# A change to a kernel

A Trainium2 kernel in raw Bass. Each change is traced through the code before it is run; then its result is given, and at the end why.

## The inputs

From the reference program:

~~~python
kernel_name = 'mk_adaln_ffn_d1_seqx_r2_3c370b'
_drawn_inputs = setup_inputs
def setup_inputs(seed: int=0):
    np.random.seed(seed)
    _w = jnp.asarray
    def _rec_inputs():
        import jax
        import jax.numpy as jnp
        _rk = jax.random.key(seed)
        x = -0.0003929 + 0.9999 * jax.random.normal(jax.random.fold_in(_rk, 1), (128, 128, 512), jnp.float32)
        _lenS = 128 - jax.random.randint(jax.random.fold_in(_rk, 7), (128,), 0, max(1, 128 // 4) + 1, jnp.int32)
        _lenS2 = 128 - jax.random.randint(jax.random.fold_in(_rk, 8), (128,), 0, max(1, 128 // 4) + 1, jnp.int32)
        itok_B_0_63 = jax.random.randint(jax.random.fold_in(_rk, 11), (128,), 0, 64, jnp.int32)
        return (x, itok_B_0_63)
    x, itok_B_0_63 = _rec_inputs()
    def _L0_cond_setup():
        import jax, jax.numpy as jnp
        import numpy as np
        NUM_CATEGORIES = 64
        INPUT_DIM = 512
        HIDDEN_DIM = 512
        B = 128
        S = 64
        key = jax.random.key(seed)
        kx, kc, kw = jax.random.split(key, 3)
        x = jax.random.normal(kx, (B, S, INPUT_DIM), dtype=jnp.float32)
        cat_ids = jax.random.randint(kc, (B,), 0, NUM_CATEGORIES, dtype=jnp.int32)
        W = 0.02 * jax.random.normal(kw, (NUM_CATEGORIES, INPUT_DIM, HIDDEN_DIM), dtype=jnp.float32)
        b = jnp.zeros((NUM_CATEGORIES, HIDDEN_DIM), dtype=jnp.float32)
        return {'x': x, 'cat_ids': cat_ids, 'W': W, 'b': b}
    _L0_cond_all = _L0_cond_setup()
    _L0_cond_in = {k: v for k, v in _L0_cond_all.items() if k in ('W', 'b')}
    del _L0_cond_all
    def _L0_ffn_setup():
        import jax, jax.numpy as jnp
        import numpy as np
        EPS = 1e-08
        key = jax.random.key(seed)
        kx, kw = jax.random.split(key)
        x = jax.random.normal(kx, (8, 2048, 512), dtype=jnp.float32)
        weight = jax.random.normal(kw, (512, 512), dtype=jnp.float32) * (1.0 / np.sqrt(512))
        return {'x': x, 'weight': weight}
    _L0_ffn_all = _L0_ffn_setup()
    _L0_ffn_in = {k: v for k, v in _L0_ffn_all.items() if k in ('weight',)}
    del _L0_ffn_all
    return {'x': x, 'itok_B_0_63': itok_B_0_63, 'L0_cond_W': _L0_cond_in['W'], 'L0_cond_b': _L0_cond_in['b'], 'L0_ffn_weight': _L0_ffn_in['weight']}
def setup_inputs(seed=0):
    import zlib
    import numpy as np
    out = dict(_drawn_inputs(seed))
    spreads = {'L0_cond_b': (0.0, 0.1)}
    factors = {}
    for name, (base, spread) in spreads.items():
        noise = np.random.default_rng([zlib.crc32(name.encode()), seed]).standard_normal(out[name].shape)
        drawn = base * np.exp(spread * noise) if base else spread * noise
        out[name] = jnp.asarray(drawn.astype(out[name].dtype))
    for name, factor in factors.items():
        out[name] = (out[name] * factor).astype(out[name].dtype)
    return out
~~~

## The kernel

This version passes the check below.

~~~python
import concourse.bass as bass
from concourse import mybir
from contextlib import ExitStack
F32 = mybir.dt.float32
F32R = mybir.dt.float32r
BF16 = mybir.dt.bfloat16
I32 = mybir.dt.int32
I8 = mybir.dt.int8
ALU = mybir.AluOpType
ACT = mybir.ActivationFunctionType
AX = mybir.AxisListType
P = 128
EPS = 1e-8
LEVELS = 127.0
NEW, W_OFFSET, RAW_OFFSET, CATEGORY, XT_ELEMENT, ROWS_ELEMENT, COLUMNS = 0, 1, 2, 3, 4, 5, 8
SEED_OFFSET, HI_NEW, HI_OFFSET, HI_RAW, HI_OUT, HI_COLUMNS = 0, 1, 2, 3, 4, 8
CAT_COLUMNS = 4
def adaln_ffn(nc, x, x_t, itok, cond_wb, ffn_t, out):
    B, S, D = x.shape
    C, _, W_ROW = cond_wb.shape
    O, KD = D, D // P
    KH = ffn_t.shape[1] // O
    H, W_FREE = KH * P, KD * KH * P
    assert B == P and S == P and W_ROW == W_FREE + H
    U = 8
    W_RING, XT_RING, Q_RING, STAT_RING = 4, 4, 4, 4
    COND_BANKS, PS_RING = 4, 2
    LO_AHEAD, HI_AHEAD, W_AHEAD, XT_AHEAD, ROWS_AHEAD = 3, 4, 6, 5, 1
    X_AHEAD, SEED_AHEAD, T_BEHIND, Y_BEHIND, STORE_BEHIND, SCALES_FROM = 2, 3, 2, 3, 4, 3
    PIECES = 2
    PIECE = W_FREE // PIECES
    BUSY, BUSY_BEHIND = 20, 4
    ctx = ExitStack()
    with ctx:
        def sb(name, shape, dt=F32):
            return ctx.enter_context(nc.sbuf_tensor("sb_" + name, shape, dt))
        def sem(name):
            return ctx.enter_context(nc.semaphore(name))
        w_raw = sb("w_raw", [P, W_RING * W_ROW])
        w_hi = sb("w_hi", [P, W_RING * W_FREE], F32R)
        w_lo = sb("w_lo", [P, W_RING * W_FREE], F32R)
        x_rows = sb("x_rows", [P, U, D])
        xT_raw = sb("xT_raw", [P, XT_RING, D])
        xT_hi = sb("xT_hi", [P, XT_RING, D], F32R)
        xT_lo = sb("xT_lo", [P, XT_RING, D], F32R)
        a_rounded = sb("a_rounded", [P, Q_RING, H], I8)
        aT = sb("aT", [P, Q_RING, H], BF16)
        absmax = sb("absmax", [P, U])
        a_step = sb("a_step", [P, STAT_RING])
        a_inv = sb("a_inv", [P, STAT_RING])
        y_scale = sb("y_scale", [P, U])
        ident = sb("ident", [P, P])
        ones = sb("ones", [P, P])
        zeros = sb("zeros", [P, H], BF16)
        free_index = sb("free_index", [P, P])
        part_index = sb("part_index", [P, 1])
        cats_i = sb("cats_i", [1, B], I32)
        cats_bf = sb("cats_bf", [1, B], BF16)
        ones_bf = sb("ones_bf", [1, P], BF16)
        cat_col_i = sb("cat_col_i", [P, 1], I32)
        cat_col = sb("cat_col", [P, 1])
        key_row = sb("key_row", [P, B])
        key_col = sb("key_col", [P, 1])
        key_below = sb("key_below", [P, B])
        key_base = sb("key_base", [P, B])
        key_ahead = sb("key_ahead", [P, B])
        key_own = sb("key_own", [P, B])
        cat_below = sb("cat_below", [P, B])
        cat_start = sb("cat_start", [P, 1])
        first_cat = sb("first_cat", [1, 1], I32)
        next_key = sb("next_key", [1, 1], I32)
        next_element = sb("next_element", [1, 1], I32)
        n_below = sb("n_below", [P, 1])
        rank = sb("rank", [P, 1])
        is_first = sb("is_first", [P, 1], BF16)
        later_cat = sb("later_cat", [P, B], BF16)
        place = sb("place", [P, B], BF16)
        cat_col_bf = sb("cat_col_bf", [P, 1], BF16)
        part_index_bf = sb("part_index_bf", [P, 1], BF16)
        n_cats_below = sb("n_cats_below", [P, 1], I32)
        slots = sb("slots", [P, 1], I32)
        w_offset_col = sb("w_offset_col", [P, 1], BF16)
        raw_offset_col = sb("raw_offset_col", [P, 1], BF16)
        table = sb("table", [1, B + W_AHEAD, COLUMNS], I32)
        act_table = sb("act_table", [1, B + HI_AHEAD + STORE_BEHIND, HI_COLUMNS], I32)
        ffn_raw = sb("ffn_raw", [P, KH * O])
        ffn_abs = sb("ffn_abs", [P, KH * O], BF16)
        ffn_sum = sb("ffn_sum", [P, 1])
        w_scale = sb("w_scale", [P, 1])
        w_step = sb("w_step", [P, 1])
        half_up = sb("half_up", [P, 1])
        half_down = sb("half_down", [P, 1])
        ffn_minus = sb("ffn_minus", [P, KH * O], BF16)
        ffnT = sb("ffnT", [P, KH, O], BF16)
        marks = sb("marks", [P, 1])
        def ps(name, dt=F32, n=512):
            return ctx.enter_context(nc.psum_tensor("ps_" + name, [P, n], dt))
        cond_ps = [ps(f"cond{n}") for n in range(COND_BANKS)]
        y_ps = [ps(f"y{n}") for n in range(PS_RING)]
        aT_ps = [ps(f"aT{n}") for n in range(PS_RING)]
        last_halves = (cond_ps[2], cond_ps[0])
        def y_bank(step, n):
            return cond_ps[1] if type(step) is int and step == B - 2 else y_ps[n % PS_RING]
        cats_loaded = sem("cats_loaded")
        cat_col_loaded = sem("cat_col_loaded")
        ffn_loaded = sem("ffn_loaded")
        w0_loaded = [sem(f"w0_loaded{k}") for k in range(KD)]
        bias0_loaded = sem("bias0_loaded")
        xT_loaded = [sem(f"xT_loaded{n}") for n in range(XT_RING)]
        rows_loaded = [sem(f"rows_loaded{n}") for n in range(U)]
        w_loaded = [sem(f"w_loaded{n}") for n in range(U)]
        w_half_loaded = [sem(f"w_half_loaded{n}") for n in range(U)]
        stored = [sem(f"stored{n}") for n in range(U)]
        consts_done = sem("consts_done")
        start_dve = sem("start_dve")
        cats_there = sem("cats_there")
        cats_spread = sem("cats_spread")
        first_there = sem("first_there")
        next_there = sem("next_there")
        firsts_there = sem("firsts_there")
        bias0_added = sem("bias0_added")
        w0_lo_pool_done = sem("w0_lo_pool_done")
        placed = sem("placed")
        offsets_there = sem("offsets_there")
        ffn_summed = sem("ffn_summed")
        ffn_sum_mm_done = sem("ffn_sum_mm_done")
        ffn_scaled = sem("ffn_scaled")
        ffn_minus_done = sem("ffn_minus_done")
        ffn_ternary = sem("ffn_ternary")
        table_done = sem("table_done")
        act_table_done = sem("act_table_done")
        elements_done = sem("elements_done")
        counts_mm_done = sem("counts_mm_done")
        elements_mm_done = sem("elements_mm_done")
        table_mm_done = sem("table_mm_done")
        banks_opened = sem("banks_opened")
        w0_hi_done = sem("w0_hi_done")
        w0_lo_done = sem("w0_lo_done")
        x_taken = sem("x_taken")
        absmax_taken = sem("absmax_taken")
        x_hi_done = sem("x_hi_done")
        x_lo_done = sem("x_lo_done")
        w_hi_done = sem("w_hi_done")
        w_lo_done = sem("w_lo_done")
        raw_freed = sem("raw_freed")
        bias_seeded = sem("bias_seeded")
        cond_mm_done = sem("cond_mm_done")
        absmax_done = sem("absmax_done")
        a_step_done = sem("a_step_done")
        a_inv_done = sem("a_inv_done")
        y_scale_done = sem("y_scale_done")
        a_rounded_done = sem("a_rounded_done")
        aT_done = sem("aT_done")
        aT_moved = sem("aT_moved")
        aT_moved_by_dve = sem("aT_moved_by_dve")
        y_mm_done = sem("y_mm_done")
        y_done = sem("y_done")
        block = ctx.enter_context(nc.Block())
        def row_of(eng, step, first, n):
            _, values = nc.values_load_multi_w_load_instructions(
                table[0:1, bass.ds(step, 1), first:first + n].rearrange("a s c -> a (s c)"),
                engines=[eng.engine], skip_runtime_bounds_check_because=
                "the table's entries are clamped or ranks among 128 when it is computed")
            return values
        def bounded(eng, value, most):
            return nc.s_assert_within(value, 0, most, skip_runtime_bounds_check_because=
                                      "the table's entries are clamped categories, ranks and slots")
        def w_slot(eng, step):
            new, offset = row_of(eng, step, NEW, 2)
            return bounded(eng, new, 1), bounded(eng, offset, (W_RING - 1) * W_FREE)
        def w_raw_slot(eng, step):
            new, offset, raw = row_of(eng, step, NEW, 3)
            return (bounded(eng, new, 1), bounded(eng, offset, (W_RING - 1) * W_FREE),
                    bounded(eng, raw, (W_RING - 1) * W_ROW))
        def over_steps(eng, body):
            for u in range(U):
                body(0, u, True, False)
            with eng.Fori(1, B // U - 1) as group:
                r0 = eng.snap(group * U)
                for u in range(U):
                    body(r0, u, False, False)
            for u in range(U):
                body(B - U, u, False, True)
        def xT_landed(step, n):
            return (step - n) * (16 // XT_RING) + 16
        def rows_landed(step, n):
            return (step - n) * (16 // U) + 16
        def w_landed(step, n):
            return (step - n) * (16 // U) + (0 if n == 0 else 16)
        def parts_of_aT(n):
            packed = aT_ps[n % PS_RING][:, 0:P].bitcast(I8)
            return (aT[:, n % Q_RING, :].rearrange("p (k s) -> p k s", k=KH),
                    packed.rearrange("p (s k) -> p k s", k=KH))
        @block.sync
        def _(sp):
            sp.dma_start(cats_i[:, :], itok.rearrange("(a b) -> a b", a=1)).then_inc(cats_loaded, 16)
            sp.dma_start(xT_raw[:, 0, :], x_t[0, :, :]).then_inc(xT_loaded[0], 16)
            sp.dma_start(cat_col_i[:, :], itok.rearrange("(p a) -> p a", a=1)).then_inc(cat_col_loaded, 16)
            def load_xT(element, n):
                sp.dma_start(xT_raw[:, n, :],
                             x_t[bass.ds(element, 1), :, :].rearrange("a p f -> (a p) f")).then_inc(xT_loaded[n], 16)
            def load_rows(element, n):
                sp.dma_start(x_rows[:, n, :],
                             x[bass.ds(element, 1), :, :].rearrange("a s d -> (a s) d")).then_inc(rows_loaded[n], 16)
            def load_w(new, _, raw, category, n, freed):
                new = bounded(sp, new, 1)
                raw = bounded(sp, raw, (W_RING - 1) * W_ROW)
                category = bounded(sp, category, C - 1)
                with sp.If(new > 0):
                    if freed is not None:
                        sp.wait_ge(w_lo_done, freed * PIECES)
                        sp.sem_inc(raw_freed, 1)
                        sp.wait_ge(bias_seeded, freed)
                    sp.dma_start(w_raw[:, bass.ds(raw, PIECE)],
                                 cond_wb[bass.ds(category, 1), :, 0:PIECE].rearrange("c p f -> (c p) f"),
                                 ).then_inc(w_half_loaded[n], 16)
                    sp.dma_start(w_raw[:, bass.ds(raw + PIECE, W_ROW - PIECE)],
                                 cond_wb[bass.ds(category, 1), :, PIECE:W_ROW].rearrange("c p f -> (c p) f"),
                                 ).then_inc(w_loaded[n], 16)
                with sp.Else():
                    sp.sem_inc(w_half_loaded[n], 16)
                    sp.sem_inc(w_loaded[n], 16)
            sp.wait_ge(first_there, 1)
            _, (category,) = nc.values_load_multi_w_load_instructions(
                first_cat[0:1, 0:1], engines=[sp.engine], skip_runtime_bounds_check_because="a clamped category")
            category = bounded(sp, category, C - 1)
            for k in range(KD):
                sp.dma_start(w_raw[:, k * H:(k + 1) * H],
                             cond_wb[bass.ds(category, 1), :, k * H:(k + 1) * H].rearrange("c p f -> (c p) f"),
                             ).then_inc(w0_loaded[k], 16)
            sp.dma_start(w_raw[:, W_FREE:W_ROW],
                         cond_wb[bass.ds(category, 1), :, W_FREE:W_ROW].rearrange("c p f -> (c p) f")).then_inc(bias0_loaded, 16)
            sp.wait_ge(next_there, 1)
            _, (element,) = nc.values_load_multi_w_load_instructions(
                next_element[0:1, 0:1], engines=[sp.engine], skip_runtime_bounds_check_because="an element among 128")
            load_xT(bounded(sp, element, B - 1), 1)
            sp.dma_start(ffn_raw[:, :], ffn_t[:, :]).then_inc(ffn_loaded, 16)
            def xT_of(row):
                (element,) = row_of(sp, row, XT_ELEMENT, 1)
                return bounded(sp, element, B - 1)
            sp.wait_ge(elements_done, 3)
            for step in range(2, XT_RING + 1):
                if step == XT_RING:
                    sp.wait_ge(x_lo_done, 1)
                load_xT(xT_of(step + W_AHEAD - XT_AHEAD), step % XT_RING)
            sp.wait_ge(table_done, 1)
            for step in range(1, W_RING):
                load_w(*row_of(sp, step, NEW, 4), step, None)
            for step in range(W_RING, W_AHEAD):
                row = row_of(sp, step, NEW, XT_ELEMENT + 1)
                if step == W_RING:
                    sp.wait_ge(w0_lo_done, KD // 2)
                    sp.wait_ge(w0_lo_pool_done, KD // 2)
                    sp.wait_ge(bias0_added, 1)
                load_w(*row[0:4], step, None if step == W_RING else step - W_RING)
                ahead = step - W_AHEAD + XT_AHEAD
                if ahead > XT_RING:
                    sp.wait_ge(x_lo_done, ahead - XT_RING + 1)
                    load_xT(bounded(sp, row[XT_ELEMENT], B - 1), ahead % XT_RING)
            sp.dma_start(x_rows[:, 0, :], x[0, :, :]).then_inc(rows_loaded[0], 16)
            def body(r0, u, first, last):
                r = r0 + u
                row = row_of(sp, r + W_AHEAD, NEW, ROWS_ELEMENT + 1)
                if not last or u + XT_AHEAD < U:
                    sp.wait_ge(x_lo_done, r + XT_AHEAD - XT_RING + 1)
                    load_xT(bounded(sp, row[XT_ELEMENT], B - 1), (u + XT_AHEAD) % XT_RING)
                if not last or u + ROWS_AHEAD < U:
                    n = (u + ROWS_AHEAD) % U
                    if not first or u + ROWS_AHEAD >= U:
                        sp.wait_ge(stored[n], rows_landed(r + ROWS_AHEAD - U, n))
                    load_rows(bounded(sp, row[ROWS_ELEMENT], B - 1), n)
                if not last or u + W_AHEAD < U:
                    load_w(*row[0:4], (u + W_AHEAD) % U, r + W_AHEAD - W_RING)
            over_steps(sp, body)
            elements = []
            for step in range(B - STORE_BEHIND, B):
                _, (element,) = nc.values_load_multi_w_load_instructions(
                    act_table[0:1, step + HI_AHEAD + STORE_BEHIND:step + HI_AHEAD + STORE_BEHIND + 1,
                              HI_OUT:HI_OUT + 1].rearrange("a s c -> a (s c)"),
                    engines=[sp.engine], skip_runtime_bounds_check_because="an element among 128")
                elements.append(bounded(sp, element, B - 1))
            for step in range(B - STORE_BEHIND, B):
                element = elements[step - B + STORE_BEHIND]
                end = O // 2 if step == B - 1 else O
                sp.wait_ge(y_done, step + 1)
                sp.dma_start(out[bass.ds(element, 1), :, 0:end].rearrange("a s o -> (a s) o"),
                             x_rows[:, step % U, 0:end]).then_inc(stored[step % U], 16)
            for n in range(U):
                sp.wait_ge(stored[n], 16 * (B // U) + (16 if n == U - 1 else 0))
        @block.gpsimd
        def _(pool):
            pool.memset(ones_bf[:, :], 1.0).then_inc(consts_done, 1)
            pool.memset(zeros[:, :], 0.0).then_inc(consts_done, 1)
            pool.iota(free_index[:, :], [[1, P]], base=0, channel_multiplier=0,
                      allow_small_or_imprecise_dtypes=True).then_inc(consts_done, 1)
            pool.iota(part_index[:, :], [[1, 1]], base=0, channel_multiplier=1,
                      allow_small_or_imprecise_dtypes=True).then_inc(consts_done, 1)
            pool.memset(ident[:, :], 1.0).then_inc(consts_done, 1)
            pool.wait_ge(consts_done, 5)
            pool.affine_select(out=ident[:, :], in_=ident[:, :], compare_op=ALU.is_equal, fill=0.0,
                               base=0, pattern=[[-1, P]], channel_multiplier=1).then_inc(consts_done, 1)
            pool.memset(table[:, :, :], 0).then_inc(consts_done, 1)
            pool.memset(act_table[:, :, :], 0).then_inc(consts_done, 1)
            pool.memset(ones[:, :], 1.0).then_inc(consts_done, 1)
            def split_x_high(step, n):
                m = n % XT_RING
                pool.wait_ge(xT_loaded[m], xT_landed(step, m))
                pool.sem_inc(x_taken, 1)
                pool.tensor_copy(xT_hi[:, m, :], xT_raw[:, m, :]).then_inc(x_hi_done, 1)
            def split_x_low(step, n):
                m = n % XT_RING
                pool.wait_ge(x_hi_done, step + 1)
                pool.tensor_tensor(xT_lo[:, m, :], xT_raw[:, m, :], xT_hi[:, m, :].bitcast(F32),
                                   ALU.subtract).then_inc(x_lo_done, 1)
            split_x_high(0, 0)
            split_x_low(0, 0)
            for k in range(0, KD, 2):
                pool.wait_ge(w0_hi_done, k + 1)
                pool.tensor_tensor(w_lo[:, k * H:(k + 1) * H], w_raw[:, k * H:(k + 1) * H],
                                   w_hi[:, k * H:(k + 1) * H].bitcast(F32), ALU.subtract).then_inc(w0_lo_pool_done, 1)
            for step in range(1, X_AHEAD):
                split_x_high(step, step)
                split_x_low(step, step)
            split_x_high(X_AHEAD, X_AHEAD)
            def scale_of(step, n):
                pool.wait_ge(absmax_done, step + 1)
                pool.sem_inc(absmax_taken, 1)
                pool.tensor_scalar(y_scale[:, n:n + 1], absmax[:, n:n + 1], EPS, w_step[:, 0:1],
                                   ALU.add, ALU.mult).then_inc(y_scale_done, 1)
            def body(r0, u, first, last):
                r = r0 + u
                pool.wait_ge(cond_mm_done, r + 1)
                if not last or u + X_AHEAD < U:
                    split_x_low(r + X_AHEAD, (u + X_AHEAD) % U)
                if first and u == SCALES_FROM:
                    pool.wait_ge(ffn_scaled, 1)
                    for step in range(SCALES_FROM):
                        scale_of(step, step)
                if not first or u >= SCALES_FROM:
                    scale_of(r, u)
                if not last or u + X_AHEAD + 1 < U:
                    split_x_high(r + X_AHEAD + 1, (u + X_AHEAD + 1) % U)
            over_steps(pool, body)
        @block.scalar
        def _(act):
            def act_row(step):
                _, (seeded, new, offset, raw, element) = nc.values_load_multi_w_load_instructions(
                    act_table[0:1, bass.ds(step, 1), 0:HI_OUT + 1].rearrange("a s c -> a (s c)"),
                    engines=[act.engine], skip_runtime_bounds_check_because=
                    "the table's entries are flags, places in rings, and elements among 128, when it is computed")
                return (bounded(act, seeded, (W_RING - 1) * W_ROW), bounded(act, new, 1),
                        bounded(act, offset, (W_RING - 1) * W_FREE), bounded(act, raw, (W_RING - 1) * W_ROW),
                        bounded(act, element, B - 1))
            def seed(raw, n):
                act.activation(cond_ps[n % COND_BANKS][:, :], w_raw[:, bass.ds(raw + W_FREE, H)],
                               ACT.Copy).then_inc(bias_seeded, 1)
            def split_high(new, offset, raw, step, n):
                with act.If(new > 0):
                    for piece in range(PIECES):
                        act.wait_ge((w_half_loaded[n], w_loaded[n])[piece], w_landed(step, n))
                        at = offset + piece * PIECE
                        act.activation(w_hi[:, bass.ds(at, PIECE)], w_raw[:, bass.ds(raw + piece * PIECE, PIECE)],
                                       ACT.Copy).then_inc(w_hi_done, 1)
                with act.Else():
                    if type(step) is not int or step > 1:
                        act.wait_ge(w_hi_done, (step - 1) * PIECES)
                    act.sem_inc(w_hi_done, PIECES)
            act.wait_ge(consts_done, 2)
            act.activation(marks[:, 0:1], zeros[:, 0:1], ACT.Abs)
            def w0_high(k):
                act.wait_ge(w0_loaded[k], 16)
                act.activation(w_hi[:, k * H:(k + 1) * H], w_raw[:, k * H:(k + 1) * H],
                               ACT.Copy).then_inc(w0_hi_done, 1)
            for k in range(KD):
                w0_high(k)
            act.wait_ge(consts_done, 8)
            act.wait_ge(elements_mm_done, 1)
            for column, behind in ((XT_ELEMENT, W_AHEAD - XT_AHEAD), (ROWS_ELEMENT, W_AHEAD - ROWS_AHEAD)):
                act.activation(table[:, behind:behind + B, column], y_ps[1][0:1, 0:B],
                               ACT.Copy).then_inc(elements_done, 1)
            act.activation(act_table[:, HI_AHEAD + STORE_BEHIND:HI_AHEAD + STORE_BEHIND + B, HI_OUT], y_ps[1][0:1, 0:B],
                           ACT.Copy).then_inc(elements_done, 1)
            act.wait_ge(table_done, 1)
            for step in range(1, SEED_AHEAD):
                (seeded,) = row_of(act, step, RAW_OFFSET, 1)
                seeded = bounded(act, seeded, (W_RING - 1) * W_ROW)
                act.wait_ge(w_loaded[step], 16)
                if step == 1:
                    act.wait_ge(banks_opened, COND_BANKS - 2)
                    act.wait_ge(bias0_loaded, 16)
                seed(seeded, step)
            act.wait_ge(ffn_loaded, 16)
            act.activation(ffn_abs[:, :], ffn_raw[:, :], ACT.Abs,
                           accum_out=ffn_sum[:, 0:1]).then_inc(ffn_summed, 1)
            act.activation(act_table[:, HI_AHEAD - SEED_AHEAD:HI_AHEAD - SEED_AHEAD + B, SEED_OFFSET], table[:, 0:B, RAW_OFFSET],
                           ACT.Copy).then_inc(act_table_done, 1)
            act.activation(act_table[:, 0:B, HI_NEW:HI_RAW + 1], table[:, 0:B, NEW:RAW_OFFSET + 1],
                           ACT.Copy).then_inc(act_table_done, 1)
            act.wait_ge(act_table_done, 2)
            def round_off(step, n):
                act.wait_ge(a_inv_done, step + 1)
                act.activation(a_rounded[:, n % Q_RING, :], cond_ps[n % COND_BANKS][:, :], ACT.Copy,
                               scale=a_inv[:, n % STAT_RING:n % STAT_RING + 1]).then_inc(a_rounded_done, 1)
            for step in range(1, HI_AHEAD):
                _, new, offset, raw, _ = act_row(step)
                split_high(new, offset, raw, step, step)
                if step == 1:
                    round_off(0, 0)
            def store(element, step, n):
                act.wait_ge(y_done, step + 1)
                act.dma_start(out[bass.ds(element, 1), :, :].rearrange("a s o -> (a s) o"),
                              x_rows[:, n, :]).then_inc(stored[n], 16)
            def move(step, n, first):
                act.wait_ge(aT_done, step + 1)
                if not first or n >= Q_RING:
                    act.wait_ge(y_mm_done, step - Q_RING + 1)
                act.activation(*parts_of_aT(n), ACT.Copy).then_inc(aT_moved, 1)
            def body(r0, u, first, last):
                r = r0 + u
                seeded, new, offset, raw, element = act_row(r + HI_AHEAD)
                if not last or u + SEED_AHEAD < U:
                    n = (u + SEED_AHEAD) % U
                    act.wait_ge(w_loaded[n], w_landed(r + SEED_AHEAD, n))
                    if first and u + SEED_AHEAD == COND_BANKS - 1:
                        act.wait_ge(banks_opened, COND_BANKS - 1)
                    if not first or u + SEED_AHEAD >= COND_BANKS:
                        act.wait_ge(a_rounded_done, r + SEED_AHEAD - COND_BANKS + 1)
                    seed(seeded, n)
                if first and u == 0:
                    round_off(1, 1)
                    move(0, 0, True)
                elif first and u == T_BEHIND:
                    move(1, 1, True)
                elif not first or u > T_BEHIND + 1:
                    move(r - T_BEHIND, (u - T_BEHIND) % U, first)
                if not first or u >= Q_RING:
                    act.wait_ge(aT_done, r - Q_RING + 1)
                if not first or u > 1:
                    round_off(r, u)
                if not first or u >= STORE_BEHIND:
                    store(element, r - STORE_BEHIND, (u - STORE_BEHIND) % U)
                if last and u == U - 1:
                    act.wait_ge(aT_done, B)
                    act.wait_ge(y_mm_done, B - Q_RING)
                    act.activation(*parts_of_aT(U - 1), ACT.Copy).then_inc(aT_moved, 1)
                if not last or u + HI_AHEAD < U:
                    split_high(new, offset, raw, r + HI_AHEAD, (u + HI_AHEAD) % U)
            over_steps(act, body)
            (_, _, _, _, element) = act_row(B - 1 + HI_AHEAD + STORE_BEHIND)
            act.wait_ge(y_done, B + 1)
            act.dma_start(out[bass.ds(element, 1), :, O // 2:O].rearrange("a s o -> (a s) o"),
                          x_rows[:, U - 1, O // 2:O]).then_inc(stored[U - 1], 16)
        @block.vector
        def _(dve):
            begun = [0]
            def begin(instruction):
                begun[0] += 1
                instruction.then_inc(start_dve, 1)
            def done():
                dve.wait_ge(start_dve, begun[0])
            dve.wait_ge(cats_loaded, 16)
            dve.tensor_scalar(first_cat[:, :], cats_i[:, 0:1], 0.0, float(C - 1), ALU.max, ALU.min).then_inc(first_there, 1)
            dve.tensor_scalar(cats_bf[:, :], cats_i[:, :], 0.0, float(C - 1), ALU.max, ALU.min).then_inc(cats_there, 1)
            cat_row = aT_ps[0][:, 0:B]
            dve.wait_ge(cats_spread, 1)
            dve.wait_ge(consts_done, 6)
            begin(dve.scalar_tensor_tensor(key_base[:, :], cat_row[:, :], float(B), free_index[:, :], ALU.mult, ALU.add))
            begin(dve.tensor_scalar(key_ahead[:, :], cat_row[:, :], cat_row[:, 0:1], -float(2 * C * B), ALU.is_equal, ALU.mult))
            done()
            begin(dve.tensor_tensor(key_row[:, :], key_base[:, :], key_ahead[:, :], ALU.add))
            done()
            begin(dve.tensor_reduce(next_key[:, :], key_row[0:1, 1:B], AX.X, ALU.min))
            begin(dve.scalar_tensor_tensor(key_own[:, :], key_row[:, :], 1.0, ident[:, :], ALU.mult, ALU.mult,
                                           accum_out=key_col[:, 0:1]))
            done()
            dve.tensor_scalar(next_element[:, :], next_key[:, :], B - 1, None, ALU.bitwise_and).then_inc(next_there, 1)
            begin(dve.tensor_copy(part_index_bf[:, :], part_index[:, :]))
            begin(dve.tensor_tensor(cat_start[:, :], key_col[:, :], part_index[:, :], ALU.subtract))
            begin(dve.tensor_scalar(key_below[:, :], key_row[:, :], key_col[:, 0:1], 0.0, ALU.is_lt, ALU.add,
                                    accum_out=rank[:, 0:1]))
            done()
            dve.tensor_scalar(place[:, :], free_index[:, :], rank[:, 0:1], None, ALU.is_equal).then_inc(placed, 1)
            begin(dve.tensor_scalar(cat_below[:, :], key_row[:, :], cat_start[:, 0:1], 0.0, ALU.is_lt, ALU.add,
                                    accum_out=n_below[:, 0:1]))
            begin(dve.tensor_scalar(later_cat[:, :], key_row[:, :], -float(B), cat_start[:, 0:1], ALU.add, ALU.is_ge))
            dve.wait_ge(cat_col_loaded, 16)
            begin(dve.tensor_scalar(cat_col_bf[:, :], cat_col_i[:, :], 0.0, float(C - 1), ALU.max, ALU.min))
            done()
            dve.tensor_tensor(is_first[:, :], rank[:, :], n_below[:, :], ALU.is_equal).then_inc(firsts_there, 1)
            def w0_low(k):
                dve.wait_ge(w0_hi_done, k + 1)
                dve.tensor_tensor(w_lo[:, k * H:(k + 1) * H], w_raw[:, k * H:(k + 1) * H],
                                  w_hi[:, k * H:(k + 1) * H].bitcast(F32), ALU.subtract).then_inc(w0_lo_done, 1)
            w0_low(1)
            dve.wait_ge(counts_mm_done, 1)
            begin(dve.tensor_copy(n_cats_below[:, :], y_ps[0][:, 0:1]))
            done()
            begin(dve.tensor_scalar(slots[:, 0:1], n_cats_below[:, :], W_RING - 1, None, ALU.bitwise_and))
            done()
            begin(dve.tensor_scalar(w_offset_col[:, :], slots[:, 0:1], float(W_FREE), None, ALU.mult))
            begin(dve.tensor_scalar(raw_offset_col[:, :], slots[:, 0:1], float(W_ROW), None, ALU.mult))
            done()
            dve.sem_inc(offsets_there, 1)
            dve.wait_ge(table_mm_done, 1)
            dve.wait_ge(consts_done, 7)
            dve.tensor_copy(table[:, 0:B, 0:CAT_COLUMNS],
                            cond_ps[COND_BANKS - 1][0:1, :].rearrange("a (b c) -> a b c", c=CAT_COLUMNS)).then_inc(table_done, 1)
            w0_low(3)
            def split_low(new, offset, raw, step):
                with dve.If(new > 0):
                    for piece in range(PIECES):
                        at = offset + piece * PIECE
                        dve.wait_ge(w_hi_done, (step - 1) * PIECES + piece + 1)
                        dve.tensor_tensor(w_lo[:, bass.ds(at, PIECE)], w_raw[:, bass.ds(raw + piece * PIECE, PIECE)],
                                          w_hi[:, bass.ds(at, PIECE)].bitcast(F32), ALU.subtract).then_inc(w_lo_done, 1)
                with dve.Else():
                    if type(step) is not int or step > 1:
                        dve.wait_ge(w_lo_done, (step - 1) * PIECES)
                    dve.sem_inc(w_lo_done, PIECES)
            dve.wait_ge(table_done, 1)
            split_low(*w_raw_slot(dve, 1), 1)
            def ternary_begin():
                dve.wait_ge(ffn_sum_mm_done, 1)
                begin(dve.tensor_scalar(w_scale[:, :], y_ps[0][:, 8:9], 1.0 / (O * H), EPS, ALU.mult, ALU.add))
                done()
                begin(dve.tensor_scalar(half_up[:, :], w_scale[:, :], 0.5, None, ALU.mult))
                begin(dve.tensor_scalar(half_down[:, :], w_scale[:, :], -0.5, None, ALU.mult))
                dve.tensor_scalar(w_step[:, :], w_scale[:, :], 1.0 / LEVELS, None, ALU.mult).then_inc(ffn_scaled, 1)
                done()
                dve.tensor_scalar(ffn_minus[:, :], ffn_raw[:, :], half_down[:, 0:1], None,
                                  ALU.is_lt).then_inc(ffn_minus_done, 1)
            def ternary_end():
                dve.wait_ge(ffn_minus_done, 1)
                dve.scalar_tensor_tensor(ffnT[:, :, :].rearrange("p k o -> p (k o)"), ffn_raw[:, :], half_up[:, 0:1],
                                         ffn_minus[:, :], ALU.is_gt, ALU.subtract).then_inc(ffn_ternary, 1)
            def result(step, n):
                dve.wait_ge(y_mm_done, step + 1)
                dve.wait_ge(y_scale_done, step + 1)
                dve.wait_ge(rows_loaded[n], rows_landed(step, n))
                dve.scalar_tensor_tensor(x_rows[:, n, :], y_bank(step, n)[:, :], y_scale[:, n:n + 1],
                                         x_rows[:, n, :], ALU.mult, ALU.add).then_inc(y_done, 1)
            def body(r0, u, first, last):
                r = r0 + u
                s = u % STAT_RING
                if not last and not (first and u == 0) or last and u + LO_AHEAD < U:
                    new, offset, raw = w_raw_slot(dve, r + LO_AHEAD)
                if first and u == 1:
                    ternary_begin()
                dve.wait_ge(cond_mm_done, r + 1)
                if first and u == 0:
                    dve.wait_ge(bias0_loaded, 16)
                    dve.tensor_tensor(cond_ps[0][:, :], cond_ps[0][:, :], w_raw[:, W_FREE:W_ROW], ALU.add).then_inc(bias0_added, 1)
                    dve.wait_ge(bias0_added, 1)
                dve.tensor_reduce(absmax[:, u:u + 1], cond_ps[u % COND_BANKS][:, :], AX.X, ALU.max,
                                  apply_absolute_value=True).then_inc(absmax_done, 1)
                dve.wait_ge(absmax_done, r + 1)
                dve.tensor_scalar(a_step[:, s:s + 1], absmax[:, u:u + 1], EPS, 1.0 / LEVELS,
                                  ALU.add, ALU.mult).then_inc(a_step_done, 1)
                dve.wait_ge(a_step_done, r + 1)
                dve.reciprocal(a_inv[:, s:s + 1], a_step[:, s:s + 1]).then_inc(a_inv_done, 1)
                if first and u == 0:
                    for step in range(2, LO_AHEAD):
                        split_low(*w_raw_slot(dve, step), step)
                    new, offset, raw = w_raw_slot(dve, LO_AHEAD)
                elif first and u == 1:
                    ternary_end()
                elif last and u == U - 1:
                    dve.wait_ge(aT_done, B - 1)
                    dve.wait_ge(y_mm_done, B - 1 - Q_RING)
                    dve.tensor_copy(*parts_of_aT(U - 2)).then_inc(aT_moved_by_dve, 1)
                if not last or u + LO_AHEAD < U:
                    split_low(new, offset, raw, r + LO_AHEAD)
                if not first or u >= Y_BEHIND:
                    result(r - Y_BEHIND, (u - Y_BEHIND) % U)
            over_steps(dve, body)
            for u in range(U - Y_BEHIND, U - 1):
                result(B - U + u, u)
            dve.wait_ge(y_scale_done, B)
            dve.wait_ge(rows_loaded[U - 1], rows_landed(B - 1, U - 1))
            s = U - 1
            for half in range(2):
                dve.wait_ge(y_mm_done, B + half)
                dve.scalar_tensor_tensor(x_rows[:, U - 1, half * O // 2:(half + 1) * O // 2], last_halves[half][:, 0:O // 2],
                                         y_scale[:, s:s + 1], x_rows[:, U - 1, half * O // 2:(half + 1) * O // 2],
                                         ALU.mult, ALU.add).then_inc(y_done, 1)
        @block.tensor
        def _(pe):
            def open_bank(n):
                pe.matmul(cond_ps[n][:, :], zeros[:, 0:P], zeros[:, :], start=True, stop=True,
                          skip_group_check=True).then_inc(banks_opened, 1)
            pe.wait_ge(consts_done, 2)
            for n in range(1, COND_BANKS - 1):
                open_bank(n)
            pe.wait_ge(cats_there, 1)
            pe.matmul(aT_ps[0][:, 0:B], ones_bf[:, :], cats_bf[:, :], start=True, stop=True).then_inc(cats_spread, 1)
            for _ in range(BUSY):
                pe.matmul(cond_ps[0][:, :], zeros[:, 0:P], zeros[:, :], start=True, stop=True)
            pe.wait_ge(placed, 1)
            pe.matmul(y_ps[1][0:1, 0:B], part_index_bf[:, 0:1], place[:, :], start=True, stop=True).then_inc(elements_mm_done, 1)
            table_ps = cond_ps[COND_BANKS - 1][0:1, :].rearrange("a (b c) -> a b c", c=CAT_COLUMNS)
            pe.wait_ge(firsts_there, 1)
            pe.matmul(y_ps[0][:, 0:1], later_cat[:, :], is_first[:, :], start=True, stop=True).then_inc(counts_mm_done, 1)
            pe.matmul(table_ps[:, :, NEW], is_first[:, 0:1], place[:, :], start=True, stop=False, skip_group_check=True)
            pe.matmul(table_ps[:, :, CATEGORY], cat_col_bf[:, 0:1], place[:, :], start=False, stop=False, skip_group_check=True)
            def rest_of_table():
                pe.wait_ge(offsets_there, 1)
                pe.matmul(table_ps[:, :, W_OFFSET], w_offset_col[:, 0:1], place[:, :], start=False, stop=False, skip_group_check=True)
                pe.matmul(table_ps[:, :, RAW_OFFSET], raw_offset_col[:, 0:1], place[:, :], start=False, stop=True,
                          skip_group_check=True).then_inc(table_mm_done, 1)
            for _ in range(BUSY_BEHIND):
                pe.matmul(cond_ps[0][:, :], zeros[:, 0:P], zeros[:, :], start=True, stop=True)
            rest_of_table()
            def second_product(step, n, first):
                if type(step) is int and step == B - 2:
                    pe.wait_ge(aT_moved_by_dve, 1)
                    pe.wait_ge(a_rounded_done, B - 2)
                else:
                    pe.wait_ge(aT_moved, step + 1)
                if first and n == 0:
                    pe.wait_ge(ffn_ternary, 1)
                if y_bank(step, n) is y_ps[n % PS_RING] and (not first or n >= PS_RING):
                    pe.wait_ge(y_done, step - PS_RING + 1)
                for k in range(KH):
                    last_mm = pe.matmul(y_bank(step, n)[:, :], aT[:, n % Q_RING, k * P:(k + 1) * P],
                                        ffnT[:, k, :], start=(k == 0), stop=(k == KH - 1))
                last_mm.then_inc(y_mm_done, 1)
            def a_transpose(step, n, first):
                pe.wait_ge(a_rounded_done, step + 1)
                if first and n == 0:
                    pe.wait_ge(consts_done, 6)
                if not first or n >= PS_RING:
                    pe.wait_ge(aT_moved, step - PS_RING + 1)
                pe.transpose(aT_ps[n % PS_RING][:, 0:P], a_rounded[:, n % Q_RING, :].bitcast(F32),
                             ident[:, :]).then_inc(aT_done, 1)
            def behind(r, u, first):
                if not first or u >= T_BEHIND:
                    a_transpose(r - T_BEHIND, (u - T_BEHIND) % U, first)
                if not first or u >= Y_BEHIND:
                    second_product(r - Y_BEHIND, (u - Y_BEHIND) % U, first)
            def body(r0, u, first, last):
                r = r0 + u
                start = first and u == 0
                if start:
                    offset = 0
                else:
                    _, offset = w_slot(pe, r)
                    if first and u == 2:
                        pe.wait_ge(ffn_summed, 1)
                        pe.wait_ge(consts_done, 9)
                        pe.matmul(y_ps[0][:, 8:9], ones[:, :], ffn_sum[:, :], start=True, stop=True).then_inc(ffn_sum_mm_done, 1)
                    behind(r - 1, u - 1, first)
                pe.wait_ge(x_lo_done, r + 1)
                if not start:
                    pe.wait_ge(bias_seeded, r)
                n = u % XT_RING
                for k in range(KD):
                    if start:
                        pe.wait_ge((w0_lo_pool_done, w0_lo_done)[k % 2], k // 2 + 1)
                    elif k * PIECES % KD == 0:
                        pe.wait_ge(w_lo_done, (r - 1) * PIECES + k * PIECES // KD + 1)
                    x_hi_k = xT_hi[:, n, k * P:(k + 1) * P]
                    x_lo_k = xT_lo[:, n, k * P:(k + 1) * P]
                    w_hi_k = w_hi[:, bass.ds(offset + k * H, H)]
                    w_lo_k = w_lo[:, bass.ds(offset + k * H, H)]
                    ps_cond = cond_ps[u % COND_BANKS][:, :]
                    pe.matmul(ps_cond, x_hi_k, w_hi_k, start=(start and k == 0), stop=False, skip_group_check=True)
                    pe.matmul(ps_cond, x_hi_k, w_lo_k, start=False, stop=False, skip_group_check=True)
                    last_mm = pe.matmul(ps_cond, x_lo_k, w_hi_k, start=False, stop=(k == KD - 1), skip_group_check=True)
                last_mm.then_inc(cond_mm_done, 1)
                if start:
                    pe.wait_ge(table_done, 1)
                    open_bank(COND_BANKS - 1)
                if last and u == U - 1:
                    a_transpose(r - T_BEHIND, u - T_BEHIND, False)
                    a_transpose(r - 1, u - 1, False)
                    second_product(r - Y_BEHIND, u - Y_BEHIND, False)
                    second_product(r - 2, u - 2, False)
                    a_transpose(r, u, False)
                    second_product(r - 1, u - 1, False)
                    pe.wait_ge(aT_moved, B - 1)
                    for half in range(2):
                        for k in range(KH):
                            last_mm = pe.matmul(last_halves[half][:, 0:O // 2], aT[:, u % Q_RING, k * P:(k + 1) * P],
                                                ffnT[:, k, half * O // 2:(half + 1) * O // 2], start=(k == 0), stop=(k == KH - 1))
                        last_mm.then_inc(y_mm_done, 1)
            over_steps(pe, body)
def kernel(x, itok_B_0_63, L0_cond_W, L0_cond_b, L0_ffn_weight):
    import numpy as np
    import concourse.bacc as bacc
    from concourse.bass_utils import run_bass_kernel_spmd
    nc = bacc.Bacc("TRN2", target_bir_lowering=False, num_devices=1)
    x, w, ffn = np.asarray(x), np.asarray(L0_cond_W), np.asarray(L0_ffn_weight)
    B, S, D = x.shape
    C, _, H = w.shape
    O = ffn.shape[0]
    x_t = x.reshape(B, S, D // P, P).transpose(0, 3, 2, 1).reshape(B, P, D // P * S)
    w_rows = w.reshape(C, D // P, P, H).transpose(0, 2, 1, 3).reshape(C, P, D // P * H)
    b_rows = np.broadcast_to(np.asarray(L0_cond_b)[:, None, :], (C, P, H))
    wb_rows = np.concatenate([w_rows, b_rows], axis=2)
    ffn_rows = ffn.T.reshape(P, H // P * O)
    arrays, args = {}, []
    given = {"x": x, "x_t": x_t, "itok": itok_B_0_63, "cond_wb": wb_rows, "ffn_t": ffn_rows}
    for name, a in given.items():
        a = np.ascontiguousarray(a)
        arrays[name] = a
        args.append(nc.dram_tensor(name, a.shape, mybir.dt.from_np(a.dtype), kind="ExternalInput").ap())
    out = nc.dram_tensor("out", x.shape, mybir.dt.float32, kind="ExternalOutput").ap()
    adaln_ffn(nc, *args, out)
    return run_bass_kernel_spmd(nc, [arrays], core_ids=[0]).results[0]["out"]
~~~

## The check

Each version is built for the chip and then run in the instruction-level simulator with its race detector on. The run must end, and the outputs must be finite and agree with the reference within bounds. A version can fail by a data race, a semaphore race, a deadlock, NaN or inf, wrong values, a read of memory that it has not written, or a refusal by the build. The simulator fills memory that was never written with NaN and refuses most reads of bytes that still belong to an earlier tile.

## Change 1, to the kernel above

~~~diff
--- before.py
+++ after.py
@@ -27,6 +27,7 @@
     COND_BANKS, PS_RING = 4, 2
     LO_AHEAD, HI_AHEAD, W_AHEAD, XT_AHEAD, ROWS_AHEAD = 3, 4, 6, 5, 1
     X_AHEAD, SEED_AHEAD, T_BEHIND, Y_BEHIND, STORE_BEHIND, SCALES_FROM = 2, 3, 2, 3, 4, 3
+    FFN_STEP, Y_FIRST = 4, 5
     PIECES = 2
     PIECE = W_FREE // PIECES
     BUSY, BUSY_BEHIND = 20, 4
@@ -181,6 +182,9 @@
                     body(r0, u, False, False)
             for u in range(U):
                 body(B - U, u, False, True)
+        def first_second_products(u):
+            begun = 2 * (u - Y_FIRST + 1) - 1
+            return range(max(begun - 2, 0), begun) if u >= Y_FIRST else range(0)
         def xT_landed(step, n):
             return (step - n) * (16 // XT_RING) + 16
         def rows_landed(step, n):
@@ -234,7 +238,6 @@
             _, (element,) = nc.values_load_multi_w_load_instructions(
                 next_element[0:1, 0:1], engines=[sp.engine], skip_runtime_bounds_check_because="an element among 128")
             load_xT(bounded(sp, element, B - 1), 1)
-            sp.dma_start(ffn_raw[:, :], ffn_t[:, :]).then_inc(ffn_loaded, 16)
             def xT_of(row):
                 (element,) = row_of(sp, row, XT_ELEMENT, 1)
                 return bounded(sp, element, B - 1)
@@ -257,6 +260,7 @@
                 if ahead > XT_RING:
                     sp.wait_ge(x_lo_done, ahead - XT_RING + 1)
                     load_xT(bounded(sp, row[XT_ELEMENT], B - 1), ahead % XT_RING)
+            sp.dma_start(ffn_raw[:, :], ffn_t[:, :]).then_inc(ffn_loaded, 16)
             sp.dma_start(x_rows[:, 0, :], x[0, :, :]).then_inc(rows_loaded[0], 16)
             def body(r0, u, first, last):
                 r = r0 + u
@@ -389,9 +393,6 @@
                     act.wait_ge(banks_opened, COND_BANKS - 2)
                     act.wait_ge(bias0_loaded, 16)
                 seed(seeded, step)
-            act.wait_ge(ffn_loaded, 16)
-            act.activation(ffn_abs[:, :], ffn_raw[:, :], ACT.Abs,
-                           accum_out=ffn_sum[:, 0:1]).then_inc(ffn_summed, 1)
             act.activation(act_table[:, HI_AHEAD - SEED_AHEAD:HI_AHEAD - SEED_AHEAD + B, SEED_OFFSET], table[:, 0:B, RAW_OFFSET],
                            ACT.Copy).then_inc(act_table_done, 1)
             act.activation(act_table[:, 0:B, HI_NEW:HI_RAW + 1], table[:, 0:B, NEW:RAW_OFFSET + 1],
@@ -415,6 +416,7 @@
                 if not first or n >= Q_RING:
                     act.wait_ge(y_mm_done, step - Q_RING + 1)
                 act.activation(*parts_of_aT(n), ACT.Copy).then_inc(aT_moved, 1)
+            stores = []
             def body(r0, u, first, last):
                 r = r0 + u
                 seeded, new, offset, raw, element = act_row(r + HI_AHEAD)
@@ -428,22 +430,33 @@
                     seed(seeded, n)
                 if first and u == 0:
                     round_off(1, 1)
+                elif first and u == 1:
+                    split_high(new, offset, raw, r + HI_AHEAD, (u + HI_AHEAD) % U)
                     move(0, 0, True)
-                elif first and u == T_BEHIND:
-                    move(1, 1, True)
                 elif not first or u > T_BEHIND + 1:
                     move(r - T_BEHIND, (u - T_BEHIND) % U, first)
                 if not first or u >= Q_RING:
                     act.wait_ge(aT_done, r - Q_RING + 1)
                 if not first or u > 1:
                     round_off(r, u)
-                if not first or u >= STORE_BEHIND:
+                if first and u == T_BEHIND:
+                    move(1, 1, True)
+                    act.wait_ge(ffn_loaded, 16)
+                    act.activation(ffn_abs[:, :], ffn_raw[:, :], ACT.Abs,
+                                   accum_out=ffn_sum[:, 0:1]).then_inc(ffn_summed, 1)
+                if first and u >= STORE_BEHIND:
+                    stores.append(element)
+                    if u > Y_FIRST:
+                        for _ in range(2):
+                            step = u - STORE_BEHIND + 1 - len(stores)
+                            store(stores.pop(0), step, step)
+                elif not first:
                     store(element, r - STORE_BEHIND, (u - STORE_BEHIND) % U)
                 if last and u == U - 1:
                     act.wait_ge(aT_done, B)
                     act.wait_ge(y_mm_done, B - Q_RING)
                     act.activation(*parts_of_aT(U - 1), ACT.Copy).then_inc(aT_moved, 1)
-                if not last or u + HI_AHEAD < U:
+                if (not last or u + HI_AHEAD < U) and not (first and u == 1):
                     split_high(new, offset, raw, r + HI_AHEAD, (u + HI_AHEAD) % U)
             over_steps(act, body)
             (_, _, _, _, element) = act_row(B - 1 + HI_AHEAD + STORE_BEHIND)
@@ -544,8 +557,6 @@
                 s = u % STAT_RING
                 if not last and not (first and u == 0) or last and u + LO_AHEAD < U:
                     new, offset, raw = w_raw_slot(dve, r + LO_AHEAD)
-                if first and u == 1:
-                    ternary_begin()
                 dve.wait_ge(cond_mm_done, r + 1)
                 if first and u == 0:
                     dve.wait_ge(bias0_loaded, 16)
@@ -562,7 +573,8 @@
                     for step in range(2, LO_AHEAD):
                         split_low(*w_raw_slot(dve, step), step)
                     new, offset, raw = w_raw_slot(dve, LO_AHEAD)
-                elif first and u == 1:
+                elif first and u == FFN_STEP - 1:
+                    ternary_begin()
                     ternary_end()
                 elif last and u == U - 1:
                     dve.wait_ge(aT_done, B - 1)
@@ -570,7 +582,10 @@
                     dve.tensor_copy(*parts_of_aT(U - 2)).then_inc(aT_moved_by_dve, 1)
                 if not last or u + LO_AHEAD < U:
                     split_low(new, offset, raw, r + LO_AHEAD)
-                if not first or u >= Y_BEHIND:
+                if first:
+                    for step in first_second_products(u):
+                        result(step, step)
+                else:
                     result(r - Y_BEHIND, (u - Y_BEHIND) % U)
             over_steps(dve, body)
             for u in range(U - Y_BEHIND, U - 1):
@@ -635,8 +650,11 @@
             def behind(r, u, first):
                 if not first or u >= T_BEHIND:
                     a_transpose(r - T_BEHIND, (u - T_BEHIND) % U, first)
-                if not first or u >= Y_BEHIND:
-                    second_product(r - Y_BEHIND, (u - Y_BEHIND) % U, first)
+                if first:
+                    for step in first_second_products(u):
+                        second_product(step, step, True)
+                else:
+                    second_product(r - Y_BEHIND, (u - Y_BEHIND) % U, False)
             def body(r0, u, first, last):
                 r = r0 + u
                 start = first and u == 0
@@ -644,10 +662,6 @@
                     offset = 0
                 else:
                     _, offset = w_slot(pe, r)
-                    if first and u == 2:
-                        pe.wait_ge(ffn_summed, 1)
-                        pe.wait_ge(consts_done, 9)
-                        pe.matmul(y_ps[0][:, 8:9], ones[:, :], ffn_sum[:, :], start=True, stop=True).then_inc(ffn_sum_mm_done, 1)
                     behind(r - 1, u - 1, first)
                 pe.wait_ge(x_lo_done, r + 1)
                 if not start:
@@ -658,6 +672,10 @@
                         pe.wait_ge((w0_lo_pool_done, w0_lo_done)[k % 2], k // 2 + 1)
                     elif k * PIECES % KD == 0:
                         pe.wait_ge(w_lo_done, (r - 1) * PIECES + k * PIECES // KD + 1)
+                    if first and u == FFN_STEP and k == KD - 1:
+                        pe.wait_ge(ffn_summed, 1)
+                        pe.wait_ge(consts_done, 9)
+                        pe.matmul(y_ps[0][:, 8:9], ones[:, :], ffn_sum[:, :], start=True, stop=True).then_inc(ffn_sum_mm_done, 1)
                     x_hi_k = xT_hi[:, n, k * P:(k + 1) * P]
                     x_lo_k = xT_lo[:, n, k * P:(k + 1) * P]
                     w_hi_k = w_hi[:, bass.ds(offset + k * H, H)]
~~~

### Trace

1. Hunks in order.
   - Constants `FFN_STEP, Y_FIRST = 4, 5`.
   - `first_second_products(u)`, a Python helper giving step numbers.
   - SP: the `ffn_raw` load moves behind the `load_w` and `load_xT` prologue (`ffn_loaded`).
   - ACT: the `ffn_abs`/`ffn_sum` activation leaves the prologue for `u == 2` (`ffn_summed`). `move(0)` goes to u=1 behind an early `split_high(5)`, `move(1)` behind `round_off(2)`, and first-group stores are batched through the list `stores` (`y_done`, `stored`).
   - DVE: `ternary_begin` and `ternary_end` move to u=3, and first-group `result` calls follow the helper (`y_mm_done`, `y_done`).
   - PE: first-group `second_product` calls follow the helper (`y_ps`, `aT`), and the `ffn_sum` matmul moves into step 4 at k=3 (`y_ps[0]`, `ffn_sum_mm_done`).

2. Helper values. `begun = 2 * (u - Y_FIRST + 1) - 1` gives 1 at u=5, 3 at u=6, 5 at u=7. The ranges are {0}, {1,2}, {3,4}, and empty below 5. A caller reaching u=5, 6 and 7 covers steps 0 to 4 once.

3. SP order. `load_w(4)` waits for `w0_lo_done`, `w0_lo_pool_done` and `bias0_added`; step 5 waits for `w_lo_done` 2 and `bias_seeded` 1. Does any of these need `ffn_loaded`? `bias0_added` comes in DVE u=0, and `split_low(1)` and the seeds precede ACT's u=2. The load is reached. `ahead` is 3 and 4 there, so the inner x_lo wait is never emitted.

4. ACT at u=0 to 2. At u=1, `split_high` targets step 5, and the guard `not (first and u == 1)` stops a second call. `move(0)` needs `aT_done` 1 from `behind(2)` in PE body 3, which comes after cond step 2; seeds 1 and 2 are in the prologue, and w_lo 2 comes from DVE u=0. `move(1)` needs transpose 1 at the head of PE body 4, whose earlier cond step 3 needs seed 3 (ACT u=0), w_hi 3 (prologue) and w_lo 3 (DVE u=0). No cycle.

5. Could the ternary work at DVE u=3 wait on itself? It waits for `ffn_sum_mm_done`, issued in PE step 4 before k=3. PE needs `w_lo_done` 8 at k=2, given by `split_low(4)` at DVE u=1; `x_lo_done` 5 from Pool r=2; `bias_seeded` 4 from ACT u=1; and `ffn_summed` from ACT u=2. All lie earlier. Pool's `wait_ge(ffn_scaled, 1)` at u=3 follows `split_x_low(5)`, so it blocks nothing PE needs for step 4.

6. The sum matmul sits amid the `cond_ps[0]` group but writes `y_ps[0]`. The Trainium skill's PSUM page says `first_mm` clears bits only in the output's bank and quadrants, so the cond accumulation keeps its bits. DVE reads column 8 in `ternary_begin`; product 0 waits for `ffn_ternary`, which follows that read. `ffn_raw` is ordered for DVE through `ffn_summed` and `ffn_sum_mm_done`.

7. ACT stores. `stores` has one entry at u=4, two at u=5, three at u=6. At u=6 the steps are 6-4+1-3=0, then 1; at u=7, with two entries, 2 then 3. Group 1 begins with store(4). Elements are popped in the order appended, so each matches its step. SP's `stored[0]` wait at u=7 is met by ACT u=6.

8. DVE results. First group: u=5 does {0}, u=6 {1,2}, u=7 {3,4}. At r=8 it does result(5). Every step has one result.

9. PE products. Does PE also reach helper argument 7? The caller is `behind(r - 1, u - 1, first)`, under `else` of `start`. Body u=6 passes 5: product 0. Body u=7 passes 6: products 1 and 2. The first group ends with arguments 0 to 6 only. The next call, at r0=8 and u=0, is `behind(7, -1, False)`, which takes the new `else`: `second_product(r - Y_BEHIND, ...)` = product 4. Product 3 is therefore issued nowhere. Before the change, `behind(6, 6, True)` issued it.

10. Consequence for counts. After products 0, 1 and 2, `y_mm_done` is 3; product 4 makes it 4. From there, value c means product c is complete, not c-1. result(3) waits for 4, then reads `y_bank(3, 3)` = `y_ps[1]`, which still holds product 1. Step 3's output is wrong but finite. product 5 waits for `y_done` 4, so that read is ordered before the bank's next write, and no race arises.

11. Does the run stall soon afterwards? result(4) at DVE u=7 waits for 5, meaning product 5 in PE body 9. That body needs cond step 8 first: w_lo 8 is from DVE u=5, `x_lo_done` 9 from Pool r=6, seed 8 from ACT r=5. product 5 needs `aT_moved` 6, which is `move(5)` in ACT r=7, ahead of store(3). All arrive.

12. Middle trip, r=64. result(61) waits for 62, meaning product 62 in PE body 66. PE needs cond steps 64 and 65, whose w_lo come from DVE r=61 and 62; transpose 63 needs `a_rounded_done` 64, and `move(62)` is in ACT r=64 before store(60). product 62 needs `y_done` 61, already given by result(60). The one-count lag is sustained. Buffer-reuse waits on `y_mm_done` in `move` become stricter, so no race opens on `aT`.

13. Last trip. In body 127 PE issues products 123, 124, 125 and 126, then two halves. product 125 waits for `y_done` 124, from result(123), which needs count 124 = product 124, just issued. product 126 uses `cond_ps[1]` and has no `y_done` wait. ACT's `wait_ge(y_mm_done, B - Q_RING)` (124) and DVE's wait for 123 are met.

14. Total increments of `y_mm_done`: steps 0 to 126 are 127, less step 3 is 126, plus two halves makes 128. The DVE tail runs `dve.wait_ge(y_mm_done, B + half)`. half=0 needs 128 and passes; half=1 needs 129. PE has finished and nobody else increments this semaphore. DVE waits for ever.

15. That blocks more: `y_done` stops at 128, so ACT's `act.wait_ge(y_done, B + 1)` never passes and its final store is not issued. SP's last wait on `stored[7]` needs 16*16+16 = 272 and misses the final 16. The block cannot end on any schedule.

16. Weighing. The moved FFN work, early moves and batched stores close. The one fault is the skipped product 3, from PE calling the helper one step behind DVE. It corrupts the output of step 3, but outputs are compared only after the run ends, and the run cannot end: 128 increments against a wait for 129. The forecast is a hang in the DVE tail.

Verdict before the run: it deadlocks (chance of passing: 2 in 100).

### Result

The version deadlocked.

~~~text
DeadlockException: Deadlock detected!
simulate(): machine quiescent with 6 timeline(s) still parked — deadlock:
  The program has branches, so an instruction said to be still to come may never run.
  Core 0: DVE is stuck at I-4824 (TensorScalarPtr, kernel.py:598): y_mm_done (Sem186) is 128 and must be >= 129. Everything found on this core that adds to it has run; PE I-6401 (Matmult, kernel.py:701) is the last in program order.
  Core 0: PE is stuck at I-6410 (EventSemaphore, just after kernel.py:701): barrier_Pool_Activation_PE_DVE_SP_release (Sem97) is 0 and must be >= 1. PL I-6417 (EventSemaphore) would add 4, but comes 1 instruction after I-6416, where PL is stuck.
  Core 0: SP is stuck at I-6402 (UnconditionalBranch): stored7 (Sem143) is 256 and must be >= 272. ACT I-3421 (DMACopy, kernel.py:464) would add 16, but comes 1 instruction after I-6632, where ACT is stuck.
  Core 0: ACT is stuck at I-6632 (FusedRegOps, just before kernel.py:464): y_done (Sem187) is 128 and must be >= 129. DVE I-4824 (TensorScalarPtr, kernel.py:598) would add 1, but DVE is stuck at it.
  Core 0: PL is stuck at I-6416 (EventSemaphore, just after kernel.py:332): barrier_Pool_Activation_PE_DVE_SP_gather (Sem96) is 1 and must be >= 4. ACT I-6407 (Drain, just after kernel.py:464) would add 1, but comes 3 instructions after I-6632, where ACT is stuck; 2 more instructions would add to it.
~~~

## Trying a fix

Steps 9 and 14 found this fault: `behind` takes PE only to helper argument 6, so product 3 is never issued. Hence the message's DVE line: `y_mm_done` is 128 against 129. ACT's missing `y_done` 129 and SP's missing `stored7` 272 follow from it.

~~~diff
--- before.py
+++ after.py
@@ -686,4 +686,7 @@
                     last_mm = pe.matmul(ps_cond, x_lo_k, w_hi_k, start=False, stop=(k == KD - 1), skip_group_check=True)
                 last_mm.then_inc(cond_mm_done, 1)
+                if first and u == U - 1:
+                    for step in first_second_products(u)[:-1]:
+                        second_product(step, step, True)
                 if start:
                     pe.wait_ge(table_done, 1)
~~~

At u=7 the slice is {3}; the next body issues product 4. The total becomes 129 and each count again means its own product. Product 3 needs `aT_moved` 4 from ACT u=5 and `y_done` 2 from DVE u=6, after product 1; neither waits on it. `result(3)` then reads the right bank. The remaining risk is a race in the moved FFN work or the batched stores; the recounted orderings show none. Chance of passing: 92 in 100.

The patched version passed the check.

The run confirms that 129 increments of `y_mm_done` arrive and that the outputs agree; the patched version was not run on a chip. The patch cures the fault: the missing product is issued, with its own waits. It gives up no part of the change; product 3 only stands behind cond step 7 instead of opening a body. The helper's ranges could have been mended instead, since `behind` still stops at argument 6 while DVE goes on to 7.

## Why change 1 failed

The rule is the code's own arithmetic: a wait for a count passes only if the program issues that many increments, and no remaining instruction adds to `y_mm_done`. Before the change, `behind` issued `second_product(r - Y_BEHIND, ...)` in the first group as in the loop, so PE's calls, one body later than DVE's, skipped no step at the handover. A chip running the failing program would wait likewise (not run).

The trace in hindsight. The trace's forecast and its cause were right. Step 9 decided it, by following PE's arguments 0 to 6 into the `else` branch; steps 14 and 15 hold as well, and match the message. The failing run reached the tail, so the moved FFN load, moves and batched stores of steps 3, 4, 5 and 11 did not block it, and the patched version passed with them in place. Step 10's second effect, result(3) reading product 1 from `y_ps[1]`, follows from the code, but the failing run ended before any comparison; the patched version lacks it, since product 3 is issued there.

To carry over. When a prologue schedule is moved into a helper shared by a producer and a consumer that call it at different offsets, list the steps each caller covers up to the handover into the steady loop, then total the increments against the last wait.
